# A change to a kernel

A Trainium2 kernel in raw Bass. Each change is traced through the code before it is run; then its result is given, and at the end why.

## The inputs

From the reference program:

~~~python
kernel_name = 'mk_adj_resnorm_d1_adj_r2_7b90ea'
_drawn_inputs = setup_inputs
def setup_inputs(seed: int=0):
    np.random.seed(seed)
    _w = jnp.asarray
    def _rec_inputs():
        import jax
        import jax.numpy as jnp
        _gk = jax.random.key(seed)
        x = -0.000929 + 1 * jax.random.normal(jax.random.fold_in(_gk, 1), (1354, 256), jnp.float32)
        _w = (1.0 + jnp.arange(1354, dtype=jnp.float32)) ** (-0.5)
        _w = _w / _w.mean()
        _pij = jnp.clip(0.0118168 * _w[:, None] * _w[None, :], 0.0, 1.0)
        _a = jax.random.uniform(jax.random.fold_in(_gk, 2), (1354, 1354)) < _pij
        _af = _a.astype(jnp.float32)
        _af = _af * jax.random.uniform(jax.random.fold_in(_gk, 3), (1354, 1354), jnp.float32, 0.05, 5.22011)
        adj = _af
        return (x, adj)
    x, adj = _rec_inputs()
    def _L0_gnn_setup():
        import jax, jax.numpy as jnp
        import numpy as np
        N = 1024
        HID = 256
        H = 8
        key = jax.random.key(seed)
        ks = jax.random.split(key, 8)
        x = jax.random.normal(ks[0], (N, HID), dtype=jnp.float32)
        sp = jax.random.normal(ks[1], (N, N), dtype=jnp.float32)
        zero_mask = jax.random.uniform(ks[2], (N, N)) < 0.2
        spatial_encoding = jnp.where(zero_mask, 0.0, sp)
        edge_encoding = jax.random.normal(ks[3], (N, N), dtype=jnp.float32)
        s = 1.0 / np.sqrt(HID)
        Wq = jax.random.normal(ks[4], (HID, HID * H), dtype=jnp.float32) * s
        Wk = jax.random.normal(ks[5], (HID, HID * H), dtype=jnp.float32) * s
        Wv = jax.random.normal(ks[6], (HID, HID * H), dtype=jnp.float32) * s
        Wout = jax.random.normal(ks[7], (HID * H, HID), dtype=jnp.float32) * (1.0 / np.sqrt(HID * H))
        return {'x': x, 'spatial_encoding': spatial_encoding, 'edge_encoding': edge_encoding, 'Wq': Wq, 'Wk': Wk, 'Wv': Wv, 'Wout': Wout}
    _L0_gnn_all = _L0_gnn_setup()
    _L0_gnn_in = {k: v for k, v in _L0_gnn_all.items() if k in ('Wq', 'Wk', 'Wv', 'Wout')}
    del _L0_gnn_all
    return {'x': x, 'adj': adj, 'L0_gnn_Wq': _L0_gnn_in['Wq'], 'L0_gnn_Wk': _L0_gnn_in['Wk'], 'L0_gnn_Wv': _L0_gnn_in['Wv'], 'L0_gnn_Wout': _L0_gnn_in['Wout']}
def setup_inputs(seed=0):
    import zlib
    import numpy as np
    out = dict(_drawn_inputs(seed))
    spreads = {}
    factors = {}
    for name, (base, spread) in spreads.items():
        noise = np.random.default_rng([zlib.crc32(name.encode()), seed]).standard_normal(out[name].shape)
        drawn = base * np.exp(spread * noise) if base else spread * noise
        out[name] = jnp.asarray(drawn.astype(out[name].dtype))
    for name, factor in factors.items():
        out[name] = (out[name] * factor).astype(out[name].dtype)
    return out
~~~

## The kernel

This version passes the check below.

~~~python
import concourse.bass as bass
from concourse import mybir
from contextlib import ExitStack
FP32 = mybir.dt.float32
F32R = mybir.dt.float32r
BF16 = mybir.dt.bfloat16
ACT = mybir.ActivationFunctionType
ALU = mybir.AluOpType
N = 1354
D = 256
H = 8
P = 128
C = H
DC = D // P
TILES = -(-N // P)
NP = TILES * P
LAST = N - (TILES - 1) * P
PARTS = 3
STEP = (N - 1) // PARTS
WIN = STEP + 1
FLAT = N * C
BANK = 512
LANDS = 4
BUFS = 3
VGROUPS = ((0, 4), (4, 8), (8, TILES))
LAST_TILES = ((0, TILES - 2), (TILES - 2, TILES - 1), (TILES - 1, TILES))
EARLY = 2
TERMS = ((0, 0), (0, 1), (1, 0))
MASKED = 1e30
FLOOR = 1e6
NOFLOOR = 3e38
EPS = 1e-5
def program(nc, x, adj, wq, wk, wv, wout, y):
    kscr, qscr, vscr = (nc.dram_tensor(f"{n}_spill", (P, DC, FLAT), FP32, kind="Internal").ap() for n in "kqv")
    base = -(-nc.sbuf_base // 32) * 32
    class Region:
        at = base
        def __init__(self, size):
            size = -(-size // 32) * 32
            self.start, self.end = Region.at, Region.at + size
            Region.at = self.end
            self.next = self.start
        def put(self, name, shape, dt):
            size = 2 if dt == BF16 else 4
            for s in shape[1:]:
                size *= s
            size = -(-size // 32) * 32
            assert self.next + size <= self.end, name
            t = nc.alloc_sbuf_tensor_at(name, shape, dt, offset=self.next)
            self.next += size
            return t
        def again(self):
            self.next = self.start
            return self
    keep = Region(TILES * D * 4 + P * 4 + DC * D * 4 + 1280)
    acc = keep.put("acc", [P, TILES, D], FP32)
    ident = keep.put("ident", [P, P], FP32)
    zeros = keep.put("zeros", [P, DC, D], FP32)
    gate = keep.put("gate", [P, 1], FP32)
    nmin = keep.put("nmin", [P, 2], FP32)
    dsum = keep.put("dsum", [P, 2], FP32)
    eabs = keep.put("eabs", [P, 2], FP32)
    den = keep.put("den", [P, 2], FP32)
    rden = keep.put("rden", [P, 2], FP32)
    nabs = keep.put("nabs", [P, TILES], FP32)
    floor = keep.put("floor", [P, TILES], FP32)
    minus_floor = keep.put("minus_floor", [P, 1], FP32)
    eps = keep.put("eps", [P, 1], FP32)
    stats = keep.put("stats", [P, TILES, 6], FP32)
    mv = keep.put("mv", [P, TILES, 2], FP32)
    std = keep.put("std", [P, TILES], FP32)
    rstd = keep.put("rstd", [P, TILES], FP32)
    r = Region(4 * DC * C * D * 4)
    wk2 = [r.put(f"wk_{s}", [P, DC, C * D], F32R) for s in ("hi", "lo")]
    wv2 = [r.put(f"wv_{s}", [P, DC, C * D], F32R) for s in ("hi", "lo")]
    r.again()
    pt2 = [[r.put(f"pt_{s}{b}", [P, NP], F32R) for s in ("hi", "lo")] for b in range(2)]
    r.again()
    vt2 = [r.put(f"vt_{s}", [P, DC, NP], F32R) for s in ("hi", "lo")]
    k2 = [r.put(f"k_{s}", [P, DC, N], F32R) for s in ("hi", "lo")]
    q2 = [[r.put(f"q_{s}{b}", [P, DC, P], F32R) for s in ("hi", "lo")] for b in range(2)]
    wo_raw = r.put("wo_raw", [P, DC, D], FP32)
    wo2 = [r.put(f"wo_{s}", [P, DC, D], F32R) for s in ("hi", "lo")]
    edge = [r.put(f"edge{t}", [P, N], FP32) for t in range(EARLY)]
    r = Region(2 * DC * C * D * 4)
    wq2 = [r.put(f"wq_{s}", [P, DC, C * D], F32R) for s in ("hi", "lo")]
    r.again()
    edge += [r.put(f"edge{t}", [P, N], FP32) for t in range(EARLY, 7)]
    r = Region(2 * TILES * D * 4)
    xt2 = [r.put(f"xt_{s}", [P, DC, N], F32R) for s in ("hi", "lo")]
    r.again()
    v2 = [r.put(f"v_{s}", [P, TILES * D], F32R) for s in ("hi", "lo")]
    r = Region(WIN * C * 4)
    out_buf = [r.put("out_buf0", [P, WIN * C], FP32)]
    r.again()
    prob = [r.put(f"prob{b}", [P, NP], FP32) for b in range(2)]
    absent = r.put("absent", [P, N], BF16)
    r = Region((BUFS - 1) * WIN * C * 4)
    out_buf += [r.put(f"out_buf{i}", [P, WIN * C], FP32) for i in range(1, BUFS)]
    r.again()
    edge += [r.put(f"edge{t}", [P, N], FP32) for t in range(7, TILES)]
    r = Region(3 * DC * NP * 4)
    land = [r.put(f"land{b}", [P, C * D], FP32) for b in range(LANDS)]
    r.again()
    kraw = r.put("kraw", [P, DC, N], FP32)
    qraw = r.put("qraw", [P, DC, NP], FP32)
    vraw = r.put("vraw", [P, DC, NP], FP32)
    w2 = (wk2, wv2, wq2)
    with ExitStack() as ctx:
        ps = ctx.enter_context(nc.psum_tensor("ps", [P, 8 * BANK], FP32))
        sets = [ps[:, 4 * s * BANK:4 * (s + 1) * BANK].rearrange("p (c n) -> p c n", c=4) for s in range(2)]
        vps = [ps[:, b * BANK:(b + 2) * BANK].rearrange("p (c n) -> p c n", c=4) for b in (3, 5, 3)]
        score = ps[:, 0:N]
        ptp = ps[:, 3 * BANK:3 * BANK + NP]
        pv = [ps[:, (6 + b) * BANK:(6 + b) * BANK + D] for b in range(2)]
        xtp = [ps[:, 0:N], ps[:, 3 * BANK:3 * BANK + N]]
        def sem(name):
            return ctx.enter_context(nc.semaphore(name))
        x_clear, x_loaded, ident_made, x_turned = sem("x_clear"), sem("x_loaded"), sem("ident_made"), sem("x_turned")
        xt_hi, xt_ready = sem("xt_hi"), sem("xt_ready")
        w_loaded = [sem(f"w_loaded{b}") for b in range(LANDS)]
        w_hi, w_ready = sem("w_hi"), sem("w_ready")
        pads_done = sem("pads_done")
        wo_loaded, wo_hi, wo_ready = sem("wo_loaded"), sem("wo_hi"), sem("wo_ready")
        set_full = [sem(f"set_full{s}") for s in range(2)]
        set_free = [sem(f"set_free{s}") for s in range(2)]
        spilled = [sem(f"spilled{i}") for i in range(BUFS)]
        vt_hi, vt_ready, vp_full = sem("vt_hi"), sem("vt_ready"), sem("vp_full")
        adj_loaded = [sem(f"adj_loaded{b}") for b in range(TILES)]
        edge_clear, absent_known, edge_ready = sem("edge_clear"), sem("absent_known"), sem("edge_ready")
        no_absent, floor_ready = sem("no_absent"), sem("floor_ready")
        prob_clear, consts = sem("prob_clear"), sem("consts")
        zeros_made = sem("zeros_made")
        k_loaded, q_loaded, v_loaded = sem("k_loaded"), sem("q_loaded"), sem("v_loaded")
        k_hi, k_ready, v_hi, v_ready = sem("k_hi"), sem("k_ready"), sem("v_hi"), sem("v_ready")
        q_hi, q_ready = sem("q_hi"), sem("q_ready")
        scored, biased, exped, guarded = sem("scored"), sem("biased"), sem("exped"), sem("guarded")
        turned, pt_hi, pt_ready = sem("turned"), sem("pt_hi"), sem("pt_ready")
        summed, rden_ready, pv_done, added = sem("summed"), sem("rden_ready"), sem("pv_done"), sem("added")
        stat_done, mean_done, std_done, rstd_done, normed, stored = (
            sem("stat_done"), sem("mean_done"), sem("std_done"), sem("rstd_done"), sem("normed"), sem("stored"))
        RAISED = [*set_free, wo_ready, vp_full, scored, pv_done, added, pt_ready, biased]
        RAISED_BY_DMA = spilled
        def after(n):
            return n + 1
        def after_dma(n):
            return n * 16 + 16
        def groups():
            for g in range(12):
                m, dc, cg = g // 4, g // 2 % 2, g % 2
                i = m * DC + dc
                yield m, dc, cg, g % 2, g // 2, i % BUFS, i // BUFS
        block = ctx.enter_context(nc.Block())
        @block.sync
        def _(sp):
            sp.dma_start(acc[:, 0:TILES - 1, :], x[0:(TILES - 1) * P, :].rearrange("(t p) d -> p t d", p=P)
                         ).then_inc(x_loaded, 16)
            sp.wait_ge(x_clear, 1)
            sp.dma_start(acc[0:LAST, TILES - 1, :], x[(TILES - 1) * P:N, :]).then_inc(x_loaded, 16)
            for n, (w, k) in enumerate((w, k) for w in (wk, wv, wq) for k in range(DC)):
                if n >= LANDS:
                    sp.wait_ge(w_ready, n - LANDS + 1)
                sp.dma_start(land[n % LANDS][:, :], w[k * P:(k + 1) * P, :]).then_inc(w_loaded[n % LANDS], 16)
            with sp.Fori(0, PARTS - 1) as part:
                for m, dc, cg, s, u, buf, n in groups():
                    if cg == 1:
                        sp.wait_ge(set_free[s], after(part * 6 + u + 1))
                        sp.wait_ge(set_free[1 - s], after(part * 6 + u + 1))
                        sp.dma_start((kscr, vscr, qscr)[m][:, dc, bass.ds(part * (STEP * C), STEP * C)],
                                     out_buf[buf][:, 0:STEP * C]).then_inc(spilled[buf], 16)
            sp.wait_ge(w_ready, 3 * DC)
            for i in range(BUFS):
                sp.wait_ge(spilled[i], after_dma(2))
            sp.dma_start(kraw[:, :, :], kscr[:, :, 0:N]).then_inc(k_loaded, 16)
            sp.wait_ge(pads_done, 2)
            sp.dma_start(qraw[:, :, 0:N], qscr[:, :, 0:N]).then_inc(q_loaded, 16)
            sp.dma_start(vraw[:, :, 0:N], vscr[:, :, 0:N]).then_inc(v_loaded, 16)
            for m, dc, cg, s, u, buf, n in groups():
                if cg == 1:
                    sp.wait_ge(set_free[s], after((PARTS - 1) * 6 + u + 1))
                    sp.wait_ge(set_free[1 - s], after((PARTS - 1) * 6 + u + 1))
                    sp.dma_start((kscr, vscr, qscr)[m][:, dc, (PARTS - 1) * STEP * C:FLAT], out_buf[buf][:, :]
                                 ).then_inc(spilled[buf], 16)
                if (m, dc, cg) == (1, 1, 1):
                    for s in range(2):
                        sp.wait_ge(set_full[s], (PARTS - 1) * 6 + 4)
                    sp.dma_start(wo_raw[:, :, :], wout[0:D, :].rearrange("(c p) n -> p c n", p=P)
                                 ).then_inc(wo_loaded, 16)
                    for t in range(EARLY):
                        sp.dma_start(edge[t][:, :], adj[t * P:(t + 1) * P, :]).then_inc(adj_loaded[t], 16)
            for s in range(2):
                sp.wait_ge(set_full[s], PARTS * 6)
            for t in range(EARLY, TILES - 1):
                if t == 7:
                    for i in range(BUFS):
                        sp.wait_ge(spilled[i], after_dma(PARTS * 2))
                sp.dma_start(edge[t][:, :], adj[t * P:(t + 1) * P, :]).then_inc(adj_loaded[t], 16)
            sp.wait_ge(edge_clear, 1)
            sp.dma_start(edge[TILES - 1][0:LAST, :], adj[(TILES - 1) * P:N, :]).then_inc(adj_loaded[TILES - 1], 16)
            with sp.Fori(1, H) as h:
                sp.wait_ge(k_ready, h * DC)
                sp.dma_start(kraw[:, :, :], kscr[:, :, bass.ds(h * N, N)]).then_inc(k_loaded, 16)
                sp.wait_ge(vt_ready, h * len(VGROUPS))
                sp.dma_start(vraw[:, :, 0:N], vscr[:, :, bass.ds(h * N, N)]).then_inc(v_loaded, 16)
                sp.wait_ge(wo_ready, after(h))
                sp.dma_start(wo_raw[:, :, :], wout[bass.ds(h * D, D), :].rearrange("(c p) n -> p c n", p=P)
                             ).then_inc(wo_loaded, 16)
                sp.wait_ge(q_ready, h * TILES)
                sp.dma_start(qraw[:, :, 0:N], qscr[:, :, bass.ds(h * N, N)]).then_inc(q_loaded, 16)
            for t in range(TILES):
                rows = P if t < TILES - 1 else LAST
                sp.wait_ge(normed, t + 1)
                sp.dma_start(y[t * P:t * P + rows, :], acc[0:rows, t, :]).then_inc(stored, 16)
            sp.wait_ge(stored, 16 * TILES)
        @block.gpsimd
        def _(pool):
            for s in RAISED:
                pool.sem_inc(s, 1)
            for s in RAISED_BY_DMA:
                pool.sem_inc(s, 16)
            nc.gpsimd.memset(acc[:, TILES - 1, :], 0.0).then_inc(x_clear, 1)
            nc.gpsimd.memset(ident[:, :], 0.0).then_inc(ident_made, 1)
            pool.wait_ge(ident_made, 1)
            nc.gpsimd.affine_select(out=ident[:, :], in_=ident[:, :], compare_op=ALU.not_equal, fill=1.0, base=0,
                                    pattern=[[-1, P]], channel_multiplier=1).then_inc(ident_made, 1)
            nc.gpsimd.memset(zeros[:, :, :], 0.0).then_inc(zeros_made, 1)
            nc.gpsimd.memset(minus_floor[:, :], -FLOOR).then_inc(consts, 1)
            nc.gpsimd.memset(eps[:, :], EPS).then_inc(consts, 1)
            pool.wait_ge(w_ready, 3 * DC)
            for t in (qraw, vraw):
                nc.gpsimd.memset(t[:, :, N:NP], 0.0).then_inc(pads_done, 1)
            pool.wait_ge(spilled[0], after_dma(PARTS * 2))
            for b in range(2):
                nc.gpsimd.memset(prob[b][:, N:NP], 0.0).then_inc(prob_clear, 1)
            pool.wait_ge(zeros_made, 1)
            for s in range(2):
                pool.wait_ge(set_full[s], (PARTS - 1) * 6 + 4)
            def attend(h, first):
                def stage(t, b):
                    src = qraw[:, :, t * P:(t + 1) * P]
                    nc.gpsimd.tensor_tensor(q2[b][0][:, :, :], src, zeros[:, :, 0:P], ALU.add).then_inc(q_hi, 1)
                    pool.wait_ge(q_hi, h * TILES + t + 1)
                    nc.gpsimd.tensor_tensor(q2[b][1][:, :, :], src, q2[b][0][:, :, :].bitcast(FP32),
                                            ALU.subtract).then_inc(q_ready, 1)
                pool.wait_ge(wo_loaded, h * 16 + 16)
                pool.wait_ge(vp_full, after(h * len(VGROUPS)))
                nc.gpsimd.tensor_tensor(wo2[0][:, :, :], wo_raw[:, :, :], zeros[:, :, :], ALU.add).then_inc(wo_hi, 1)
                pool.wait_ge(wo_hi, h + 1)
                nc.gpsimd.tensor_tensor(wo2[1][:, :, :], wo_raw[:, :, :], wo2[0][:, :, :].bitcast(FP32),
                                        ALU.subtract).then_inc(wo_ready, 1)
                pool.wait_ge(q_loaded, h * 16 + 16)
                pool.wait_ge(scored, after(h * TILES))
                for t in range(TILES):
                    if t >= 2:
                        pool.wait_ge(scored, after(h * TILES + t - 1))
                    stage(t, t % 2)
                    if first and t == 2:
                        for i in range(1, BUFS):
                            pool.wait_ge(spilled[i], after_dma(PARTS * 2))
                        nc.gpsimd.memset(edge[TILES - 1][:, :], 0.0).then_inc(edge_clear, 1)
            attend(0, True)
            with pool.Fori(1, H) as h:
                attend(h, False)
        @block.scalar
        def _(act):
            for k in range(DC):
                act.wait_ge(x_turned, k + 1)
                nc.scalar.activation(xt2[0][:, k, :], xtp[k], ACT.Copy).then_inc(xt_hi, 1)
            def split_w(n):
                act.wait_ge(w_loaded[n % LANDS], 16 * (n // LANDS + 1))
                nc.scalar.activation(w2[n // DC][0][:, n % DC, :], land[n % LANDS][:, :], ACT.Copy).then_inc(w_hi, 1)
            for n in range(3 * DC):
                split_w(n)
            with act.Fori(0, PARTS) as part:
                for m, dc, cg, s, u, buf, n in groups():
                    act.wait_ge(set_full[s], part * 6 + u + 1)
                    act.wait_ge(spilled[buf], after_dma(part * 2 + n))
                    nc.scalar.activation(
                        out_buf[buf][:, :].rearrange("p (i c) -> p i c", c=C)[:, :, 4 * cg:4 * cg + 4],
                        sets[s][:, :, 0:WIN].rearrange("p c i -> p i c"), ACT.Copy,
                        scale=-0.5 * D ** -0.5 if m == 2 else 1.0).then_inc(set_free[s], 1)
            act.wait_ge(consts, 2)
            for s in range(2):
                act.wait_ge(set_full[s], (PARTS - 1) * 6 + 4)
            with act.Fori(0, H) as h:
                def turn(t, b, before):
                    act.wait_ge(turned, h * TILES + t + 1)
                    act.wait_ge(pv_done, after(before))
                    nc.scalar.activation(pt2[b][0][:, :], ptp, ACT.Copy).then_inc(pt_hi, 1)
                def exp(t, b):
                    act.wait_ge(biased, after(h * TILES + t + 1))
                    nc.scalar.activation(prob[b][:, 0:N], prob[b][:, 0:N], ACT.Exp, bias=nmin[:, b:b + 1],
                                         scale=-1.0, accum_out=dsum[:, b:b + 1]).then_inc(exped, 1)
                    nc.scalar.activation(eabs[:, b:b + 1], nmin[:, b:b + 1], ACT.Exp, bias=minus_floor[:, :]
                                         ).then_inc(guarded, 1)
                def step(t, b):
                    turn(t, b, h * TILES + t - 1)
                    exp(t + 1, 1 - b)
                act.wait_ge(k_loaded, h * 16 + 16)
                act.wait_ge(scored, after(h * TILES))
                for dc in range(DC):
                    nc.scalar.activation(k2[0][:, dc, :], kraw[:, dc, :], ACT.Copy).then_inc(k_hi, 1)
                act.wait_ge(v_loaded, h * 16 + 16)
                act.wait_ge(pv_done, after(h * TILES))
                for t0, t1 in VGROUPS:
                    nc.scalar.activation(vt2[0][:, :, t0 * P:t1 * P], vraw[:, :, t0 * P:t1 * P], ACT.Copy
                                         ).then_inc(vt_hi, 1)
                exp(0, 0)
                for g, (t0, t1) in enumerate(VGROUPS):
                    act.wait_ge(vp_full, after(h * len(VGROUPS) + g + 1))
                    nc.scalar.activation(v2[0][:, t0 * D:t1 * D].rearrange("p (c n) -> p c n", n=D),
                                         vps[g][:, 0:t1 - t0, :], ACT.Copy).then_inc(v_hi, 1)
                turn(0, 0, h * TILES)
                exp(1, 1)
                turn(1, 1, h * TILES)
                exp(2, 0)
                turn(2, 0, h * TILES + 1)
                exp(3, 1)
                with act.Fori(1, 4) as pair:
                    step(pair * 2 + 1, 1)
                    step(pair * 2 + 2, 0)
                step(TILES - 2, 1)
                turn(TILES - 1, 0, h * TILES + TILES - 2)
            for t0, t1 in LAST_TILES:
                act.wait_ge(mean_done, t1)
                nc.scalar.activation(std[:, t0:t1], mv[:, t0:t1, 1], ACT.Sqrt, bias=eps[:, :]).then_inc(std_done, 1)
        @block.vector
        def _(dve):
            for k in range(DC):
                dve.wait_ge(xt_hi, k + 1)
                nc.vector.tensor_tensor(xt2[1][:, k, :], xtp[k], xt2[0][:, k, :].bitcast(FP32), ALU.subtract
                                        ).then_inc(xt_ready, 1)
            for n in range(3 * DC):
                dve.wait_ge(w_hi, n + 1)
                nc.vector.tensor_tensor(w2[n // DC][1][:, n % DC, :], land[n % LANDS][:, :],
                                        w2[n // DC][0][:, n % DC, :].bitcast(FP32), ALU.subtract).then_inc(w_ready, 1)
            def find_edges(t):
                dve.wait_ge(adj_loaded[t], 16)
                if t == TILES - 1:
                    dve.wait_ge(edge_clear, 1)
                if t == 0:
                    dve.wait_ge(prob_clear, 2)
                else:
                    dve.wait_ge(edge_ready, t)
                nc.vector.tensor_scalar(absent[:, :], edge[t][:, :], 0.0, 0.0, ALU.is_equal, ALU.add,
                                        accum_out=nabs[:, t:t + 1]).then_inc(absent_known, 1)
                dve.wait_ge(absent_known, t + 1)
                nc.vector.scalar_tensor_tensor(out=edge[t][:, :], in0=absent[:, :], scalar=MASKED / 2,
                                               in1=edge[t][:, :], op0=ALU.mult, op1=ALU.subtract
                                               ).then_inc(edge_ready, 1)
                nc.vector.tensor_scalar(floor[:, t:t + 1], nabs[:, t:t + 1], 0.0, NOFLOOR, ALU.is_equal, ALU.mult
                                        ).then_inc(no_absent, 1)
                dve.wait_ge(no_absent, t + 1)
                nc.vector.tensor_scalar(floor[:, t:t + 1], floor[:, t:t + 1], FLOOR, None, ALU.max
                                        ).then_inc(floor_ready, 1)
                dve.wait_ge(edge_ready, t + 1)
            def split_k(h):
                for dc in range(DC):
                    dve.wait_ge(k_hi, h * DC + dc + 1)
                    nc.vector.tensor_tensor(k2[1][:, dc, :], kraw[:, dc, :], k2[0][:, dc, :].bitcast(FP32),
                                            ALU.subtract).then_inc(k_ready, 1)
            def attend(h, first, last):
                def bias(t, b, before):
                    if first and t >= EARLY:
                        find_edges(t)
                    dve.wait_ge(scored, after(h * TILES + t + 1))
                    dve.wait_ge(turned, before)
                    nc.vector.memset(gate[:, :], 0.0)
                    dve.wait_ge(floor_ready, t + 1)
                    nc.vector.tensor_tensor_reduce(
                        out=prob[b][:, 0:N], in0=score, in1=edge[t][:, :], scale=2.0, scalar=floor[:, t:t + 1],
                        op0=ALU.add, op1=ALU.min, accum_out=nmin[:, b:b + 1]).then_inc(biased, 1)
                def low(t, b):
                    dve.wait_ge(pt_hi, h * TILES + t + 1)
                    nc.vector.tensor_tensor(pt2[b][1][:, :], ptp, pt2[b][0][:, :].bitcast(FP32), ALU.subtract
                                            ).then_inc(pt_ready, 1)
                    dve.wait_ge(exped, h * TILES + t + 1)
                    dve.wait_ge(guarded, h * TILES + t + 1)
                    nc.vector.scalar_tensor_tensor(out=den[:, b:b + 1], in0=eabs[:, b:b + 1], scalar=nabs[:, t:t + 1],
                                                   in1=dsum[:, b:b + 1], op0=ALU.mult, op1=ALU.add
                                                   ).then_inc(summed, 1)
                    dve.wait_ge(summed, h * TILES + t + 1)
                    nc.vector.reciprocal(rden[:, b:b + 1], den[:, b:b + 1]).then_inc(rden_ready, 1)
                def add(t, b):
                    dve.wait_ge(pv_done, after(h * TILES + t + 1))
                    dve.wait_ge(rden_ready, h * TILES + t + 1)
                    nc.vector.scalar_tensor_tensor(out=acc[:, t, :], in0=pv[b], scalar=rden[:, b:b + 1],
                                                   in1=acc[:, t, :], op0=ALU.mult, op1=ALU.add).then_inc(added, 1)
                    if last:
                        dve.wait_ge(added, after(h * TILES + t + 1))
                        nc.vector.bn_stats(stats[:, t, :], acc[:, t, :]).then_inc(stat_done, 1)
                        dve.wait_ge(stat_done, t + 1)
                        nc.vector.bn_aggr(mv[:, t, :], stats[:, t, :]).then_inc(mean_done, 1)
                def normalise(n):
                    t0, t1 = LAST_TILES[n]
                    dve.wait_ge(std_done, n + 1)
                    nc.vector.reciprocal(rstd[:, t0:t1], std[:, t0:t1]).then_inc(rstd_done, 1)
                    dve.wait_ge(rstd_done, n + 1)
                    for t in range(t0, t1):
                        nc.vector.tensor_scalar(acc[:, t, :], acc[:, t, :], mv[:, t, 0:1], rstd[:, t:t + 1],
                                                ALU.subtract, ALU.mult).then_inc(normed, 1)
                def step(t, b):
                    bias(t + 1, 1 - b, h * TILES + t)
                    low(t, b)
                    add(t - 1, 1 - b)
                if first:
                    split_k(h)
                else:
                    dve.wait_ge(added, after(h * TILES))
                for g, (t0, t1) in enumerate(VGROUPS):
                    hi, lo = (v[:, :, t0 * P:t1 * P] for v in vt2)
                    dve.wait_ge(vt_hi, h * len(VGROUPS) + g + 1)
                    nc.vector.tensor_tensor(lo, vraw[:, :, t0 * P:t1 * P], hi.bitcast(FP32), ALU.subtract
                                            ).then_inc(vt_ready, 1)
                bias(0, 0, h * TILES)
                for g, (t0, t1) in enumerate(VGROUPS):
                    hi, lo = (v[:, t0 * D:t1 * D].rearrange("p (c n) -> p c n", n=D) for v in v2)
                    dve.wait_ge(v_hi, h * len(VGROUPS) + g + 1)
                    nc.vector.tensor_tensor(lo, vps[g][:, 0:t1 - t0, :], hi.bitcast(FP32), ALU.subtract
                                            ).then_inc(v_ready, 1)
                bias(1, 1, h * TILES)
                low(0, 0)
                for t in range(1, TILES - 1):
                    step(t, t % 2)
                low(TILES - 1, 0)
                if last:
                    normalise(0)
                else:
                    split_k(h + 1)
                add(TILES - 2, 1)
                if last:
                    normalise(1)
                add(TILES - 1, 0)
                if last:
                    normalise(2)
            for t in range(EARLY):
                find_edges(t)
            attend(0, True, False)
            with dve.Fori(1, H - 1) as h:
                attend(h, False, False)
            attend(H - 1, False, True)
        @block.tensor
        def _(pe):
            pe.wait_ge(x_loaded, 32)
            pe.wait_ge(ident_made, 2)
            for k in range(DC):
                for t in range(TILES):
                    rows = P if t < TILES - 1 else LAST
                    last = nc.tensor.transpose(xtp[k][:, t * P:t * P + rows], acc[0:rows, t, k * P:(k + 1) * P],
                                               ident[0:rows, 0:rows])
                last.then_inc(x_turned, 1)
            pe.wait_ge(xt_ready, DC)
            with pe.Fori(0, PARTS) as part:
                for m, dc, cg, s, u, buf, n in groups():
                    if (dc, cg) == (0, 0):
                        pe.wait_ge(w_ready, (m + 1) * DC)
                    pe.wait_ge(set_free[s], after(part * 6 + u))
                    for c in range(4):
                        col = (4 * cg + c) * D + dc * P
                        for n, (k, (a, b)) in enumerate((k, ab) for k in range(DC) for ab in TERMS):
                            last = nc.tensor.matmul(sets[s][:, c, 0:WIN], w2[m][a][:, k, col:col + P],
                                                    xt2[b][:, k, bass.ds(part * STEP, WIN)],
                                                    start=n == 0, stop=n == 5)
                    last.then_inc(set_full[s], 1)
            for s in range(2):
                pe.wait_ge(set_free[s], after(PARTS * 6))
            with pe.Fori(0, H) as h:
                def scores(t, b):
                    pe.wait_ge(q_ready, h * TILES + t + 1)
                    pe.wait_ge(biased, after(h * TILES + t))
                    for n0 in range(0, N, BANK):
                        n1 = min(n0 + BANK, N)
                        for n, (dc, (i, j)) in enumerate((dc, ij) for dc in range(DC) for ij in TERMS):
                            last = nc.tensor.matmul(score[:, n0:n1], q2[b][i][:, dc, :], k2[j][:, dc, n0:n1],
                                                    start=n == 0, stop=n == 5)
                    last.then_inc(scored, 1)
                def turn(t, b):
                    pe.wait_ge(exped, h * TILES + t + 1)
                    pe.wait_ge(pt_ready, after(h * TILES + t))
                    for k in range(TILES):
                        last = nc.tensor.transpose(ptp[:, k * P:(k + 1) * P], prob[b][:, k * P:(k + 1) * P],
                                                   ident[:, :])
                    last.then_inc(turned, 1)
                def attend(t, b, before):
                    pe.wait_ge(pt_ready, after(h * TILES + t + 1))
                    pe.wait_ge(added, after(before))
                    for k in range(TILES):
                        for n, (i, j) in enumerate(TERMS):
                            last = nc.tensor.matmul(pv[b], pt2[b][i][:, k * P:(k + 1) * P],
                                                    v2[j][:, k * D:(k + 1) * D],
                                                    start=k == 0 and n == 0, stop=k == TILES - 1 and n == 2)
                    last.then_inc(pv_done, 1)
                def step(t, b):
                    scores(t + 1, 1 - b)
                    turn(t, b)
                    attend(t - 1, 1 - b, h * TILES + t - 2)
                pe.wait_ge(k_ready, h * DC + DC)
                scores(0, 0)
                pe.wait_ge(wo_ready, after(h + 1))
                pe.wait_ge(added, after(h * TILES))
                for g, (t0, t1) in enumerate(VGROUPS):
                    pe.wait_ge(vt_ready, h * len(VGROUPS) + g + 1)
                    if g == 2:
                        pe.wait_ge(v_ready, h * len(VGROUPS) + 1)
                    for t in range(t0, t1):
                        for n, (dc, (a, b)) in enumerate((dc, ab) for dc in range(DC) for ab in TERMS):
                            last = nc.tensor.matmul(vps[g][:, t - t0, :], vt2[a][:, dc, t * P:(t + 1) * P],
                                                    wo2[b][:, dc, :], start=n == 0, stop=n == 5)
                    last.then_inc(vp_full, 1)
                scores(1, 1)
                pe.wait_ge(v_ready, (h + 1) * len(VGROUPS))
                turn(0, 0)
                scores(2, 0)
                turn(1, 1)
                attend(0, 0, h * TILES)
                scores(3, 1)
                turn(2, 0)
                attend(1, 1, h * TILES)
                with pe.Fori(1, 4) as pair:
                    step(pair * 2 + 1, 1)
                    step(pair * 2 + 2, 0)
                step(TILES - 2, 1)
                turn(TILES - 1, 0)
                attend(TILES - 2, 1, h * TILES + TILES - 3)
                attend(TILES - 1, 0, h * TILES + TILES - 2)
def kernel(x, adj, L0_gnn_Wq, L0_gnn_Wk, L0_gnn_Wv, L0_gnn_Wout):
    import numpy as np
    import concourse.bacc as bacc
    from concourse.bass_utils import run_bass_kernel_spmd as run
    nc = bacc.Bacc("TRN2", target_bir_lowering=False, num_devices=1)
    arrays, args = {}, []
    for name, a in (("x", x), ("adj", adj), ("wq", L0_gnn_Wq), ("wk", L0_gnn_Wk), ("wv", L0_gnn_Wv),
                    ("wout", L0_gnn_Wout)):
        a = np.ascontiguousarray(a)
        arrays["in_" + name] = a
        args.append(nc.dram_tensor("in_" + name, a.shape, mybir.dt.from_np(a.dtype), kind="ExternalInput").ap())
    args.append(nc.dram_tensor("out_y", (N, D), FP32, kind="ExternalOutput").ap())
    program(nc, *args)
    return run(nc, [arrays], core_ids=[0]).results[0]["out_y"]
~~~

## The check

Each version is built for the chip and then run in the instruction-level simulator with its race detector on. The run must end, and the outputs must be finite and agree with the reference within bounds. A version can fail by a data race, a semaphore race, a deadlock, NaN or inf, wrong values, a read of memory that it has not written, or a refusal by the build. The simulator fills memory that was never written with NaN and refuses most reads of bytes that still belong to an earlier tile. The race detector takes semaphore waits and drains, with what follows from them, as order. Queue order serves between TensorE's matmuls and transposes, except in the row-tile case below; on another engine it does not order a compute instruction's write after an earlier compute instruction's read, whatever the distance. It also counts as data races, when nothing orders them, two engines on one PSUM bank and 32-partition quadrant, reads included; two matmuls from different row tiles of one tiling mode into one bank and quadrant; and two Pool instructions in which different Q7 cores both read or both write the same 16 partitions, the cores being counted from each operand's start partition. A wait on an engine's compute instruction covers its earlier compute instructions. Most reads of SBUF or PSUM bytes last written under another tensor's name are refused, padding included.

## Change 1, to the kernel above

~~~diff
--- before.py
+++ after.py
@@ -20,6 +20,8 @@
 WIN = STEP + 1
 FLAT = N * C
 BANK = 512
+CG = 4
+EARLY_X = -(-WIN // P)
 LANDS = 4
 BUFS = 3
 VGROUPS = ((0, 4), (4, 8), (8, TILES))
@@ -109,14 +111,17 @@
     with ExitStack() as ctx:
         ps = ctx.enter_context(nc.psum_tensor("ps", [P, 8 * BANK], FP32))
         sets = [ps[:, 4 * s * BANK:4 * (s + 1) * BANK].rearrange("p (c n) -> p c n", c=4) for s in range(2)]
-        vps = [ps[:, b * BANK:(b + 2) * BANK].rearrange("p (c n) -> p c n", c=4) for b in (3, 5, 3)]
+        vps = [ps[:, b * BANK:(b + 2) * BANK].rearrange("p (c n) -> p c n", c=4) for b in (3, 5, 6)]
         score = ps[:, 0:N]
         ptp = ps[:, 3 * BANK:3 * BANK + NP]
         pv = [ps[:, (6 + b) * BANK:(6 + b) * BANK + D] for b in range(2)]
-        xtp = [ps[:, 0:N], ps[:, 3 * BANK:3 * BANK + N]]
+        xtp = [ps[:, 0:2 * BANK].rearrange("p (k n) -> p k n", k=DC)[:, :, 0:EARLY_X * P],
+               ps[:, 4 * BANK:8 * BANK].rearrange("p (k n) -> p k n", k=DC)[:, :, 0:N - EARLY_X * P]]
+        xt_nodes = ((0, EARLY_X * P), (EARLY_X * P, N))
         def sem(name):
             return ctx.enter_context(nc.semaphore(name))
-        x_clear, x_loaded, ident_made, x_turned = sem("x_clear"), sem("x_loaded"), sem("ident_made"), sem("x_turned")
+        x_early, x_clear, x_loaded, ident_made, x_turned = (
+            sem("x_early"), sem("x_clear"), sem("x_loaded"), sem("ident_made"), sem("x_turned"))
         xt_hi, xt_ready = sem("xt_hi"), sem("xt_ready")
         w_loaded = [sem(f"w_loaded{b}") for b in range(LANDS)]
         w_hi, w_ready = sem("w_hi"), sem("w_ready")
@@ -150,17 +155,30 @@
                 m, dc, cg = g // 4, g // 2 % 2, g % 2
                 i = m * DC + dc
                 yield m, dc, cg, g % 2, g // 2, i % BUFS, i // BUFS
+        def pieces():
+            half = C * D // 2
+            cut = [(0, k, g * half, (g + 1) * half) for g in range(2) for k in range(DC)]
+            cut += [(m, k, 0, C * D) for m in (1, 2) for k in range(DC)]
+            uses = [0] * LANDS
+            for m, k, c0, c1 in cut:
+                b = (m * DC + k) % LANDS
+                uses[b] += 1
+                yield m, k, c0, c1, b, uses[b]
+        K_PIECES = 2 * DC
+        PIECES = K_PIECES + 2 * DC
         block = ctx.enter_context(nc.Block())
         @block.sync
         def _(sp):
-            sp.dma_start(acc[:, 0:TILES - 1, :], x[0:(TILES - 1) * P, :].rearrange("(t p) d -> p t d", p=P)
-                         ).then_inc(x_loaded, 16)
+            sp.dma_start(acc[:, 0:EARLY_X, :], x[0:EARLY_X * P, :].rearrange("(t p) d -> p t d", p=P)
+                         ).then_inc(x_early, 16)
+            sp.dma_start(acc[:, EARLY_X:TILES - 1, :],
+                         x[EARLY_X * P:(TILES - 1) * P, :].rearrange("(t p) d -> p t d", p=P)).then_inc(x_loaded, 16)
             sp.wait_ge(x_clear, 1)
             sp.dma_start(acc[0:LAST, TILES - 1, :], x[(TILES - 1) * P:N, :]).then_inc(x_loaded, 16)
-            for n, (w, k) in enumerate((w, k) for w in (wk, wv, wq) for k in range(DC)):
-                if n >= LANDS:
-                    sp.wait_ge(w_ready, n - LANDS + 1)
-                sp.dma_start(land[n % LANDS][:, :], w[k * P:(k + 1) * P, :]).then_inc(w_loaded[n % LANDS], 16)
+            for m, k, c0, c1, b, use in pieces():
+                if m == 2:
+                    sp.wait_ge(w_ready, K_PIECES)
+                sp.dma_start(land[b][:, c0:c1], (wk, wv, wq)[m][k * P:(k + 1) * P, c0:c1]).then_inc(w_loaded[b], 16)
             with sp.Fori(0, PARTS - 1) as part:
                 for m, dc, cg, s, u, buf, n in groups():
                     if cg == 1:
@@ -168,7 +186,7 @@
                         sp.wait_ge(set_free[1 - s], after(part * 6 + u + 1))
                         sp.dma_start((kscr, vscr, qscr)[m][:, dc, bass.ds(part * (STEP * C), STEP * C)],
                                      out_buf[buf][:, 0:STEP * C]).then_inc(spilled[buf], 16)
-            sp.wait_ge(w_ready, 3 * DC)
+            sp.wait_ge(w_ready, PIECES)
             for i in range(BUFS):
                 sp.wait_ge(spilled[i], after_dma(2))
             sp.dma_start(kraw[:, :, :], kscr[:, :, 0:N]).then_inc(k_loaded, 16)
@@ -226,7 +244,7 @@
             nc.gpsimd.memset(zeros[:, :, :], 0.0).then_inc(zeros_made, 1)
             nc.gpsimd.memset(minus_floor[:, :], -FLOOR).then_inc(consts, 1)
             nc.gpsimd.memset(eps[:, :], EPS).then_inc(consts, 1)
-            pool.wait_ge(w_ready, 3 * DC)
+            pool.wait_ge(w_ready, PIECES)
             for t in (qraw, vraw):
                 nc.gpsimd.memset(t[:, :, N:NP], 0.0).then_inc(pads_done, 1)
             pool.wait_ge(spilled[0], after_dma(PARTS * 2))
@@ -263,26 +281,45 @@
                 attend(h, False)
         @block.scalar
         def _(act):
-            for k in range(DC):
-                act.wait_ge(x_turned, k + 1)
-                nc.scalar.activation(xt2[0][:, k, :], xtp[k], ACT.Copy).then_inc(xt_hi, 1)
-            def split_w(n):
-                act.wait_ge(w_loaded[n % LANDS], 16 * (n // LANDS + 1))
-                nc.scalar.activation(w2[n // DC][0][:, n % DC, :], land[n % LANDS][:, :], ACT.Copy).then_inc(w_hi, 1)
-            for n in range(3 * DC):
-                split_w(n)
-            with act.Fori(0, PARTS) as part:
+            def split_x(i):
+                n0, n1 = xt_nodes[i]
+                act.wait_ge(x_turned, i + 1)
+                nc.scalar.activation(xt2[0][:, :, n0:n1], xtp[i], ACT.Copy).then_inc(xt_hi, 1)
+            split_x(0)
+            for n, (m, k, c0, c1, b, use) in enumerate(pieces()):
+                if n == DC:
+                    split_x(1)
+                act.wait_ge(w_loaded[b], 16 * use)
+                nc.scalar.activation(w2[m][0][:, k, c0:c1], land[b][:, c0:c1], ACT.Copy).then_inc(w_hi, 1)
+            def unload(part, m, cg, s, u, buf, n):
+                act.wait_ge(set_full[s], part * 6 + u + 1)
+                act.wait_ge(spilled[buf], after_dma(part * 2 + n))
+                nc.scalar.activation(
+                    out_buf[buf][:, :].rearrange("p (i c) -> p i c", c=C)[:, :, CG * cg:CG * cg + CG],
+                    sets[s][:, :, 0:WIN].rearrange("p c i -> p i c"), ACT.Copy,
+                    scale=-0.5 * D ** -0.5 if m == 2 else 1.0).then_inc(set_free[s], 1)
+            def split_k(h):
+                act.wait_ge(k_loaded, h * 16 + 16)
+                act.wait_ge(scored, after(h * TILES))
+                for dc in range(DC):
+                    nc.scalar.activation(k2[0][:, dc, :], kraw[:, dc, :], ACT.Copy).then_inc(k_hi, 1)
+            def split_v(h):
+                act.wait_ge(v_loaded, h * 16 + 16)
+                act.wait_ge(pv_done, after(h * TILES))
+                for t0, t1 in VGROUPS:
+                    nc.scalar.activation(vt2[0][:, :, t0 * P:t1 * P], vraw[:, :, t0 * P:t1 * P], ACT.Copy
+                                         ).then_inc(vt_hi, 1)
+            with act.Fori(0, PARTS - 1) as part:
                 for m, dc, cg, s, u, buf, n in groups():
-                    act.wait_ge(set_full[s], part * 6 + u + 1)
-                    act.wait_ge(spilled[buf], after_dma(part * 2 + n))
-                    nc.scalar.activation(
-                        out_buf[buf][:, :].rearrange("p (i c) -> p i c", c=C)[:, :, 4 * cg:4 * cg + 4],
-                        sets[s][:, :, 0:WIN].rearrange("p c i -> p i c"), ACT.Copy,
-                        scale=-0.5 * D ** -0.5 if m == 2 else 1.0).then_inc(set_free[s], 1)
+                    unload(part, m, cg, s, u, buf, n)
+            for m, dc, cg, s, u, buf, n in groups():
+                unload(PARTS - 1, m, cg, s, u, buf, n)
+                if (m, dc, cg) == (1, 1, 1):
+                    split_k(0)
+                if (m, dc, cg) == (2, 0, 0):
+                    split_v(0)
             act.wait_ge(consts, 2)
-            for s in range(2):
-                act.wait_ge(set_full[s], (PARTS - 1) * 6 + 4)
-            with act.Fori(0, H) as h:
+            def attend(h, first):
                 def turn(t, b, before):
                     act.wait_ge(turned, h * TILES + t + 1)
                     act.wait_ge(pv_done, after(before))
@@ -296,22 +333,20 @@
                 def step(t, b):
                     turn(t, b, h * TILES + t - 1)
                     exp(t + 1, 1 - b)
-                act.wait_ge(k_loaded, h * 16 + 16)
-                act.wait_ge(scored, after(h * TILES))
-                for dc in range(DC):
-                    nc.scalar.activation(k2[0][:, dc, :], kraw[:, dc, :], ACT.Copy).then_inc(k_hi, 1)
-                act.wait_ge(v_loaded, h * 16 + 16)
-                act.wait_ge(pv_done, after(h * TILES))
-                for t0, t1 in VGROUPS:
-                    nc.scalar.activation(vt2[0][:, :, t0 * P:t1 * P], vraw[:, :, t0 * P:t1 * P], ACT.Copy
-                                         ).then_inc(vt_hi, 1)
-                exp(0, 0)
-                for g, (t0, t1) in enumerate(VGROUPS):
+                def split_vp(g):
+                    t0, t1 = VGROUPS[g]
                     act.wait_ge(vp_full, after(h * len(VGROUPS) + g + 1))
                     nc.scalar.activation(v2[0][:, t0 * D:t1 * D].rearrange("p (c n) -> p c n", n=D),
                                          vps[g][:, 0:t1 - t0, :], ACT.Copy).then_inc(v_hi, 1)
+                if not first:
+                    split_k(h)
+                    split_v(h)
+                exp(0, 0)
+                split_vp(0)
+                split_vp(1)
+                exp(1, 1)
+                split_vp(2)
                 turn(0, 0, h * TILES)
-                exp(1, 1)
                 turn(1, 1, h * TILES)
                 exp(2, 0)
                 turn(2, 0, h * TILES + 1)
@@ -321,19 +356,26 @@
                     step(pair * 2 + 2, 0)
                 step(TILES - 2, 1)
                 turn(TILES - 1, 0, h * TILES + TILES - 2)
+            attend(0, True)
+            with act.Fori(1, H) as h:
+                attend(h, False)
             for t0, t1 in LAST_TILES:
                 act.wait_ge(mean_done, t1)
                 nc.scalar.activation(std[:, t0:t1], mv[:, t0:t1, 1], ACT.Sqrt, bias=eps[:, :]).then_inc(std_done, 1)
         @block.vector
         def _(dve):
-            for k in range(DC):
-                dve.wait_ge(xt_hi, k + 1)
-                nc.vector.tensor_tensor(xt2[1][:, k, :], xtp[k], xt2[0][:, k, :].bitcast(FP32), ALU.subtract
+            def split_x(i):
+                n0, n1 = xt_nodes[i]
+                dve.wait_ge(xt_hi, i + 1)
+                nc.vector.tensor_tensor(xt2[1][:, :, n0:n1], xtp[i], xt2[0][:, :, n0:n1].bitcast(FP32), ALU.subtract
                                         ).then_inc(xt_ready, 1)
-            for n in range(3 * DC):
+            split_x(0)
+            for n, (m, k, c0, c1, b, use) in enumerate(pieces()):
+                if n == DC:
+                    split_x(1)
                 dve.wait_ge(w_hi, n + 1)
-                nc.vector.tensor_tensor(w2[n // DC][1][:, n % DC, :], land[n % LANDS][:, :],
-                                        w2[n // DC][0][:, n % DC, :].bitcast(FP32), ALU.subtract).then_inc(w_ready, 1)
+                nc.vector.tensor_tensor(w2[m][1][:, k, c0:c1], land[b][:, c0:c1],
+                                        w2[m][0][:, k, c0:c1].bitcast(FP32), ALU.subtract).then_inc(w_ready, 1)
             def find_edges(t):
                 dve.wait_ge(adj_loaded[t], 16)
                 if t == TILES - 1:
@@ -403,6 +445,12 @@
                     bias(t + 1, 1 - b, h * TILES + t)
                     low(t, b)
                     add(t - 1, 1 - b)
+                def split_vp(g):
+                    t0, t1 = VGROUPS[g]
+                    hi, lo = (v[:, t0 * D:t1 * D].rearrange("p (c n) -> p c n", n=D) for v in v2)
+                    dve.wait_ge(v_hi, h * len(VGROUPS) + g + 1)
+                    nc.vector.tensor_tensor(lo, vps[g][:, 0:t1 - t0, :], hi.bitcast(FP32), ALU.subtract
+                                            ).then_inc(v_ready, 1)
                 if first:
                     split_k(h)
                 else:
@@ -412,13 +460,14 @@
                     dve.wait_ge(vt_hi, h * len(VGROUPS) + g + 1)
                     nc.vector.tensor_tensor(lo, vraw[:, :, t0 * P:t1 * P], hi.bitcast(FP32), ALU.subtract
                                             ).then_inc(vt_ready, 1)
+                if first:
+                    for t in range(EARLY):
+                        find_edges(t)
                 bias(0, 0, h * TILES)
-                for g, (t0, t1) in enumerate(VGROUPS):
-                    hi, lo = (v[:, t0 * D:t1 * D].rearrange("p (c n) -> p c n", n=D) for v in v2)
-                    dve.wait_ge(v_hi, h * len(VGROUPS) + g + 1)
-                    nc.vector.tensor_tensor(lo, vps[g][:, 0:t1 - t0, :], hi.bitcast(FP32), ALU.subtract
-                                            ).then_inc(v_ready, 1)
+                split_vp(0)
+                split_vp(1)
                 bias(1, 1, h * TILES)
+                split_vp(2)
                 low(0, 0)
                 for t in range(1, TILES - 1):
                     step(t, t % 2)
@@ -428,32 +477,35 @@
                 else:
                     split_k(h + 1)
                 add(TILES - 2, 1)
+                add(TILES - 1, 0)
                 if last:
                     normalise(1)
-                add(TILES - 1, 0)
-                if last:
                     normalise(2)
-            for t in range(EARLY):
-                find_edges(t)
             attend(0, True, False)
             with dve.Fori(1, H - 1) as h:
                 attend(h, False, False)
             attend(H - 1, False, True)
         @block.tensor
         def _(pe):
-            pe.wait_ge(x_loaded, 32)
             pe.wait_ge(ident_made, 2)
-            for k in range(DC):
-                for t in range(TILES):
-                    rows = P if t < TILES - 1 else LAST
-                    last = nc.tensor.transpose(xtp[k][:, t * P:t * P + rows], acc[0:rows, t, k * P:(k + 1) * P],
-                                               ident[0:rows, 0:rows])
+            for i, tiles in enumerate((range(EARLY_X), range(EARLY_X, TILES))):
+                if i == 0:
+                    pe.wait_ge(x_early, 16)
+                else:
+                    pe.wait_ge(x_loaded, 32)
+                for k in range(DC):
+                    for t in tiles:
+                        rows, at = min(P, N - t * P), (t - tiles[0]) * P
+                        last = nc.tensor.transpose(xtp[i][:, k, at:at + rows], acc[0:rows, t, k * P:(k + 1) * P],
+                                                   ident[0:rows, 0:rows])
                 last.then_inc(x_turned, 1)
-            pe.wait_ge(xt_ready, DC)
             with pe.Fori(0, PARTS) as part:
                 for m, dc, cg, s, u, buf, n in groups():
-                    if (dc, cg) == (0, 0):
-                        pe.wait_ge(w_ready, (m + 1) * DC)
+                    if (m, dc) == (0, 0):
+                        pe.wait_ge(w_ready, (cg + 1) * DC)
+                        pe.wait_ge(xt_ready, cg + 1)
+                    elif (dc, cg) == (0, 0):
+                        pe.wait_ge(w_ready, K_PIECES + m * DC)
                     pe.wait_ge(set_free[s], after(part * 6 + u))
                     for c in range(4):
                         col = (4 * cg + c) * D + dc * P
@@ -462,8 +514,7 @@
                                                     xt2[b][:, k, bass.ds(part * STEP, WIN)],
                                                     start=n == 0, stop=n == 5)
                     last.then_inc(set_full[s], 1)
-            for s in range(2):
-                pe.wait_ge(set_free[s], after(PARTS * 6))
+            pe.wait_ge(set_free[0], after(PARTS * 6))
             with pe.Fori(0, H) as h:
                 def scores(t, b):
                     pe.wait_ge(q_ready, h * TILES + t + 1)
@@ -500,18 +551,20 @@
                 pe.wait_ge(added, after(h * TILES))
                 for g, (t0, t1) in enumerate(VGROUPS):
                     pe.wait_ge(vt_ready, h * len(VGROUPS) + g + 1)
+                    if g == 0:
+                        pe.wait_ge(set_free[1], after(PARTS * 6))
                     if g == 2:
-                        pe.wait_ge(v_ready, h * len(VGROUPS) + 1)
+                        scores(1, 1)
+                        pe.wait_ge(v_ready, h * len(VGROUPS) + 2)
                     for t in range(t0, t1):
                         for n, (dc, (a, b)) in enumerate((dc, ab) for dc in range(DC) for ab in TERMS):
                             last = nc.tensor.matmul(vps[g][:, t - t0, :], vt2[a][:, dc, t * P:(t + 1) * P],
                                                     wo2[b][:, dc, :], start=n == 0, stop=n == 5)
                     last.then_inc(vp_full, 1)
-                scores(1, 1)
-                pe.wait_ge(v_ready, (h + 1) * len(VGROUPS))
                 turn(0, 0)
                 scores(2, 0)
                 turn(1, 1)
+                pe.wait_ge(v_ready, (h + 1) * len(VGROUPS))
                 attend(0, 0, h * TILES)
                 scores(3, 1)
                 turn(2, 0)
~~~

### Trace

1. Hunks in order.
   - Constants: CG=4, EARLY_X=ceil(452/128)=4.
   - PSUM: `vps[2]` moves from banks 3-4 to 6-7. `xtp[0]` takes banks 0-1 and `xtp[1]` banks 4-7, split by nodes 0:512 and 512:1354.
   - New semaphore `x_early`.
   - `pieces()`: wk is cut into four half-width pieces, so there are 8 pieces over four `land` buffers and the `w_loaded` semaphores.
   - SP: x is loaded in two large DMAs plus the tail, weights by piece, and the wait becomes `w_ready` PIECES. Pool uses the same count.
   - ACT: `split_x` by nodes, last part unrolled with `split_k(0)` and `split_v(0)` inside, `exp(1, 1)` moved earlier, head 0 peeled.
   - DVE: `split_x`, pieces, `find_edges` moved, `split_vp(2)` after `bias(1)`, final adds reordered.
   - PE: transposes in two batches, new `w_ready`/`xt_ready` waits, `set_free` waits split, `scores(1, 1)` moved before group 2.

2. Do the x transposes stay inside banks and reach their readers in order? Batch 0 has 4 tiles of 128 columns, one bank per k. Batch 1 has tiles 4..10 at 0..768, the last being 74 wide, ending at 842 of 1024; no 128-column output crosses a bank. ACT reads `xtp[i]` after `x_turned` i+1, and DVE after `xt_hi` i+1. Batch 0 waits for `x_early` 16, a single DMA. Batch 1 waits for `x_loaded` 32, the whole sum of two DMAs. Operand shapes agree: [P,2,512] and [P,2,842].

3. Does the first projection overwrite `xtp`? Set 0 is banks 0-3 and waits for `xt_ready` 1, raised by DVE after its read of banks 0-1, itself after ACT's. Set 1 is banks 4-7 and waits for `xt_ready` 2. Part 0 reads nodes 0:452, below 512, so cg=0 needs only the first split. Later parts follow `xt_ready` 2. Closed by `pe.wait_ge(xt_ready, cg + 1)`.

4. Do the weight counts match the columns? `pieces()` yields: (wk,k0,0:1024,b0,use1), (wk,k1,0:1024,b1,use1), (wk,k0,1024:2048,b0,use2), (wk,k1,1024:2048,b1,use2), (wv,k0,b2,use1), (wv,k1,b3,use1), (wq,k0,b0,use3), (wq,k1,b1,use3). cg=0 reads columns 0..1023 after `w_ready` 2, and cg=1 reads 1024..2047 after 4. m=1 waits for 6 and m=2 for 8. These agree.

5. Are the `land` buffers reused safely? The second wk halves use other columns of land0 and land1, so their bytes do not collide. wq overwrites both after `w_ready` 4, which covers both engines' reads of all four wk pieces.

6. Which increments can meet each `w_loaded` wait? SP runs `sp.dma_start(land[b][:, c0:c1], ...).then_inc(w_loaded[b], 16)` for pieces 0 to 5 with no wait between them, since only `m == 2` has one. Pieces 0 and 2 therefore both increment `w_loaded[0]` while in flight together; pieces 1 and 3 do the same with `w_loaded[1]`. ACT's first piece does `act.wait_ge(w_loaded[b], 16 * use)` with b=0, use=1: the threshold is 16, while up to 32 can arrive from two DMAs.

7. Does the SP queue order the two? The Trainium skill's DMA page says completion is not FIFO per issuing engine, and that with two in-flight DMAs on one semaphore an earlier threshold can be passed with engine completions of the later one. So 16 may be made of 12 from piece 0 and 4 from piece 2, with columns 0:1024 of land0 incomplete. No other wait stands between: ACT has only `x_turned` 1 before it, which concerns x, and SP waits for nothing ACT does after piece 0 before issuing piece 2. In the old code the second use of a buffer was issued only after `w_ready` had confirmed the first; that wait is gone for use 2. This suspicion stays open and becomes the finding: a wait at 16 that different increments can meet.

8. The use-2 wait at 32 is exact, since use 3 is held back by `w_ready` 4. The wait at 48 is exact too.

9. Does ACT's `split_k(0)` overwrite weights still being read? It follows the unloads of groups 6 and 7 of part 2, which wait for `set_full` 16 on both sets, so PE has finished m=0 and m=1. Its `k_loaded` comes from SP code that needs only parts 0 and 1, so there is no cycle. `split_v(0)` needs `v_loaded`, issued after `pads_done`, which needs `w_ready` 8: no cycle either.

10. PSUM in the head. Group 1 fills banks 5-6, group 2 banks 6-7. PE waits for `v_ready` h*3+2 before group 2, covering ACT's and DVE's reads of group 1. `turn(0, 0)` writes banks 3-5 behind that same wait. `attend(0, 0, ...)` writes bank 6 after `v_ready` (h+1)*3. The previous head's `pv` reads are covered by `added`. Scores use banks 0-2, free after `set_free[0]`; bank 4 on waits for `set_free[1]` at g=0.

11. Does the new order stall? PE `scores(1, 1)` needs `biased` from DVE `bias(0)`, which comes before `split_vp(0)`. ACT `exp(1, 1)` needs DVE `bias(1)`, which needs that score; `split_vp(2)` comes after on both engines. PE's wait for `v_ready` +2 needs only `split_vp(0)` and `split_vp(1)`, which precede on ACT and DVE. The chain runs through.

12. `find_edges(0)` still waits for `prob_clear` 2 before writing `absent`, and precedes `bias(0)`. The final adds: `normalise(1)` needs `mean_done` 10, `normalise(2)` needs 11, both reached by the end of `add(TILES - 1, 0)`.

13. Weighing: space, values, aliasing and cycles close. The one open fault is at the first weight piece, early in the run and independent of data: `w_loaded[0]` and `w_loaded[1]` at 16 each have two unordered DMAs behind them. The wait itself is the root and matches the semaphore-race rule. The forecast is a semaphore race.

Verdict before the run: it fails with a semaphore race (chance of passing: 9 in 100).

### Result

The version failed with a semaphore race.

~~~text
SemaphoreRace: Activation (I-460) waits for semaphore $107 w_loaded0 >= 16, which can be met by SP (I-122) (incremented it to 16) and also by SP (I-124) (incremented it to 32): on hardware the wait may pass after either.
~~~

## Trying a fix

Steps 6 and 7 of the trace found this fault: Activation's I-460 waits for `w_loaded0` >= 16, which either of SP's unordered I-122 and I-124 can help meet. `w_loaded[1]` has the same slip. One semaphore per piece cures both and keeps the early loads.

~~~diff
--- before.py
+++ after.py
@@ -124,5 +124,5 @@
             sem("x_early"), sem("x_clear"), sem("x_loaded"), sem("ident_made"), sem("x_turned"))
         xt_hi, xt_ready = sem("xt_hi"), sem("xt_ready")
-        w_loaded = [sem(f"w_loaded{b}") for b in range(LANDS)]
+        w_loaded = [sem(f"w_loaded{n}") for n in range(4 * DC)]
         w_hi, w_ready = sem("w_hi"), sem("w_ready")
         pads_done = sem("pads_done")
@@ -160,9 +160,6 @@
             cut = [(0, k, g * half, (g + 1) * half) for g in range(2) for k in range(DC)]
             cut += [(m, k, 0, C * D) for m in (1, 2) for k in range(DC)]
-            uses = [0] * LANDS
             for m, k, c0, c1 in cut:
-                b = (m * DC + k) % LANDS
-                uses[b] += 1
-                yield m, k, c0, c1, b, uses[b]
+                yield m, k, c0, c1, (m * DC + k) % LANDS
         K_PIECES = 2 * DC
         PIECES = K_PIECES + 2 * DC
@@ -176,8 +173,8 @@
             sp.wait_ge(x_clear, 1)
             sp.dma_start(acc[0:LAST, TILES - 1, :], x[(TILES - 1) * P:N, :]).then_inc(x_loaded, 16)
-            for m, k, c0, c1, b, use in pieces():
+            for n, (m, k, c0, c1, b) in enumerate(pieces()):
                 if m == 2:
                     sp.wait_ge(w_ready, K_PIECES)
-                sp.dma_start(land[b][:, c0:c1], (wk, wv, wq)[m][k * P:(k + 1) * P, c0:c1]).then_inc(w_loaded[b], 16)
+                sp.dma_start(land[b][:, c0:c1], (wk, wv, wq)[m][k * P:(k + 1) * P, c0:c1]).then_inc(w_loaded[n], 16)
             with sp.Fori(0, PARTS - 1) as part:
                 for m, dc, cg, s, u, buf, n in groups():
@@ -287,8 +284,8 @@
                 nc.scalar.activation(xt2[0][:, :, n0:n1], xtp[i], ACT.Copy).then_inc(xt_hi, 1)
             split_x(0)
-            for n, (m, k, c0, c1, b, use) in enumerate(pieces()):
+            for n, (m, k, c0, c1, b) in enumerate(pieces()):
                 if n == DC:
                     split_x(1)
-                act.wait_ge(w_loaded[b], 16 * use)
+                act.wait_ge(w_loaded[n], 16)
                 nc.scalar.activation(w2[m][0][:, k, c0:c1], land[b][:, c0:c1], ACT.Copy).then_inc(w_hi, 1)
             def unload(part, m, cg, s, u, buf, n):
@@ -371,5 +368,5 @@
                                         ).then_inc(xt_ready, 1)
             split_x(0)
-            for n, (m, k, c0, c1, b, use) in enumerate(pieces()):
+            for n, (m, k, c0, c1, b) in enumerate(pieces()):
                 if n == DC:
                     split_x(1)
~~~

Each of the eight weight pieces now raises its own semaphore once by 16, and ACT waits for exactly that, so no other DMA can meet the wait. Reuse of `land` by wq still follows `w_ready` 4. Four more semaphores should fit in the 256 on the core, of which some are reserved. The remaining risk is a fault hidden by this early one, in the unrolled last part or the moved PSUM banks, but their waits trace through cleanly. Chance of passing: 86 in 100.

The patched version passed the check.

The run confirms that the fault is gone, and the check found no second one behind it; the patched version was not run on a chip. The patch cures: each of the eight piece DMAs has a semaphore of its own, and the issue order, the shared `land` buffers and the half-width pieces stay as the change had them. It adds no wait and gives up only four more semaphores. `w_loaded[1]` is mended along with `w_loaded[0]`.

## Why change 1 failed

The rule is that a threshold below the sum of the unordered DMAs in flight on one semaphore proves none of them complete. It comes from the Trainium skill's DMA page: the engines finish independently, so a later DMA's early completions can fill an earlier threshold. Before the change, four DMAs went to four buffers, and `sp.wait_ge(w_ready, n - LANDS + 1)` held back each buffer's second DMA until its first piece had been split. A chip would be exposed too: ACT could copy stale columns of `land[0]`.

The trace in hindsight. The forecast was right, by the true cause. Step 6 decided it by finding the shared semaphore, and step 7 tied it to completion order and named the removed protection. Step 8's claims hold: at most 32 can have been added before use 3, which needs `w_ready` 4. The patched version passing supports the closings of steps 2 to 5 and 9 to 12 as far as the check goes, since the patch leaves those parts alone, the buffer sharing of step 5 included. Step 8's thresholds of 32 and 48 were replaced by a 16 for each piece.

To carry over. When transfers are cut into smaller pieces that share a landing buffer and its semaphore, check that the issuer waits until the first piece's full count has arrived, directly or through its consumer's signal, before issuing the second. Otherwise give each piece its own semaphore, or let the consumer wait for the sum of all the pieces in flight; disjoint bytes do not make a shared DMA count safe.
